# A change to a kernel

A Trainium2 kernel in Tile. Each change is traced through the code before it is run; then its result is given, and at the end why.

## The inputs

From the reference program:

~~~python
kernel_name = 'mk_adaln_ffn_d1_seqx_r4_9f8172'
~~~

The reference program's inputs, by name, type and shape:

~~~text
x: float32 [64, 64, 1024]
itok_B_8_3872: int32 [64]
L0_cond_log_dt: float32 [64]
L0_cond_C: float32 [64, 64, 2]
L0_cond_log_A_real: float32 [64, 64]
L0_cond_A_imag: float32 [64, 64]
L0_cond_D: float32 [64]
L0_ffn_A: float32 [64, 16, 1024]
L0_ffn_B: float32 [64, 1024, 16]
L0_ffn_Wr: float32 [64, 1024]
~~~

## The kernel

This version passes the check below.

~~~python
import math
from contextlib import ExitStack
import numpy as np
import concourse.bacc as bacc
import concourse.bass as bass
import concourse.tile as tile
from concourse import mybir
from concourse.bass_utils import run_bass_kernel_spmd
from concourse.masks import make_identity
F32 = mybir.dt.float32
I32 = mybir.dt.int32
AF = mybir.ActivationFunctionType
ALU = mybir.AluOpType
AX = mybir.AxisListType
PSUM = bass.MemoryType.PSUM
P = 128
NB = 64
NH = 64
L = 1024
NBLK = L // P
NS = 64
NE = 64
RANK = 16
KC = NE * RANK // P
SCALING = 2.0
HG = 8
NG = NH // HG
TOK = HG * NB
NTT = TOK // P
LB = 64
LA = L // LB
NL = LB + 2 * LA
KROW = P - 1 + L
INV2PI = 1.0 / (2.0 * math.pi)
MAGIC = 12582912.0
C1 = 6.28125
C2 = round((2.0 * math.pi - C1) * 2.0**20) / 2.0**20
C3 = float(np.float32(2.0 * math.pi - C1 - C2))
PI_IN = 3.1415925
LOG2E = 1.4426950408889634
LN2_HI = 0.693359375
LN2_LO = float(np.float32(math.log(2.0) - 0.693359375))
SPLIT = 65.0
LOWEST = -3.0e38
def constants():
    c = np.zeros((P, 3 * NL + 1 + NBLK), np.float32)
    lv = np.concatenate([np.arange(LB), LB * np.arange(LA), LB * np.arange(LA)])
    first = np.concatenate([np.ones(LB + LA), np.zeros(LA)])
    cos = np.stack([first, np.concatenate([np.zeros(LB + LA), np.ones(LA)])])
    cos = np.repeat(cos, NS, axis=0)
    c[:, :NL] = lv
    c[:, NL : 2 * NL] = 0.25 * cos
    c[:, 2 * NL : 3 * NL] = (0.5 * math.pi) * cos
    c[:NS, 3 * NL] = 1.0
    c[NS:, 3 * NL] = -1.0
    c[:, 3 * NL + 1 :] = P * np.arange(NBLK)[None, :] + np.arange(P)[:, None]
    return c
def body(ctx: ExitStack, tc, x, lens, par, dvec, at, bm, wt, cst, out):
    nc = tc.nc
    V = nc.vector
    const = ctx.enter_context(tc.tile_pool(name="const", bufs=1))
    dram = ctx.enter_context(tc.tile_pool(name="dram", bufs=1, space=bass.MemoryType.DRAM))
    xp = ctx.enter_context(tc.tile_pool(name="xp", bufs=3))
    yp = ctx.enter_context(tc.tile_pool(name="yp", bufs=2))
    tp = ctx.enter_context(tc.tile_pool(name="tp", bufs=3))
    tabp = ctx.enter_context(tc.tile_pool(name="tabp", bufs=1))
    ps_c = ctx.enter_context(tc.tile_pool(name="ps_c", bufs=2, space=PSUM))
    ps_m = ctx.enter_context(tc.tile_pool(name="ps_m", bufs=3, space=PSUM))
    ps_k = ctx.enter_context(tc.tile_pool(name="ps_k", bufs=1, space=PSUM))
    ps_s = ctx.enter_context(tc.tile_pool(name="ps_s", bufs=1, space=PSUM))
    ps_g = ctx.enter_context(tc.tile_pool(name="ps_g", bufs=1, space=PSUM))
    par_sb = const.tile([P, 5, NH], F32, tag="par", name="par_sb")
    nc.sync.dma_start(par_sb, par)
    cst_sb = const.tile([P, 3 * NL + 1 + NBLK], F32, tag="cst", name="cst_sb")
    nc.scalar.dma_start(cst_sb, cst)
    d_sb = const.tile([1, NH], F32, tag="dvec", name="d_sb")
    nc.scalar.dma_start(d_sb, dvec)
    lens_sb = const.tile([P, NB], I32, tag="lens", name="lens_sb")
    nc.scalar.dma_start(lens_sb, lens.partition_broadcast(P))
    lv, qv, bv = (cst_sb[:, i * NL : (i + 1) * NL] for i in range(3))
    sgn = cst_sb[:, 3 * NL : 3 * NL + 1]
    feat = cst_sb[:, 3 * NL + 1 :]
    ident = const.tile([P, P], F32, tag="ident", name="ident")
    make_identity(nc, ident)
    krows = dram.tile([NH, KROW], F32, tag="krows", name="krows")
    zero = const.tile([NH, P - 1], F32, tag="zero", name="zero")
    nc.gpsimd.memset(zero, 0.0)
    nc.scalar.dma_start(krows[:, : P - 1], zero)
    x_tiles = {}
    def load_x(g):
        t = xp.tile([P, HG, NBLK * NB], F32, tag="x", name=f"x_{g}")
        for i in range(0, HG, 2):
            h = g * HG + i
            nc.sync.dma_start(t[:, i : i + 2, :], x[h : h + 2].rearrange("h p c -> p h c"))
        x_tiles[g] = t
    load_x(0)
    prep_ctx = ExitStack()
    prep = prep_ctx.enter_context(tc.tile_pool(name="prep", bufs=1))
    def new(name, w=NH, dtype=F32, keep=False):
        pool = const if keep else prep
        return pool.tile([P, w], dtype, tag=f"p_{name}", name=f"p_{name}")
    def tt(o, a, b, o_):
        V.tensor_tensor(out=o, in0=a, in1=b, op=o_)
        return o
    def ts(o, a, s1, o1, s2=None, o2=None):
        if o2 is None:
            V.tensor_scalar(out=o, in0=a, scalar1=s1, scalar2=None, op0=o1)
        else:
            V.tensor_scalar(out=o, in0=a, scalar1=s1, scalar2=s2, op0=o1, op1=o2)
        return o
    def stt(o, a, s, o1, b, o2):
        V.scalar_tensor_tensor(out=o, in0=a, scalar=s, in1=b, op0=o1, op1=o2)
        return o
    def exp_parts(xin, name, w):
        xc = ts(new(name + "x", w), xin, -87.0, ALU.max, 88.0, ALU.min)
        k = ts(new(name + "k", w), xc, LOG2E, ALU.mult)
        ts(k, k, MAGIC, ALU.add, MAGIC, ALU.subtract)
        stt(xc, k, -LN2_HI, ALU.mult, xc, ALU.add)
        stt(xc, k, -LN2_LO, ALU.mult, xc, ALU.add)
        q = ts(new(name + "q", w), xc, 1.0 / math.factorial(8), ALU.mult)
        for i in range(7, 0, -1):
            stt(q, q, 1.0 / math.factorial(i), ALU.add, xc, ALU.mult)
        s = new(name + "s", w, I32)
        ts(s, k, 127.0, ALU.add, 8388608.0, ALU.mult)
        return s.bitcast(F32), q
    def reduced(o, k, xh, xl, q, b):
        if q is None:
            ts(k, xh, INV2PI, ALU.mult)
        else:
            stt(k, xh, INV2PI, ALU.mult, q, ALU.add)
        yield
        ts(k, k, MAGIC, ALU.add, MAGIC, ALU.subtract)
        yield
        stt(o, k, -C1, ALU.mult, xh, ALU.add)
        yield
        stt(o, k, -C2, ALU.mult, o, ALU.add)
        yield
        if xl is not None:
            tt(o, o, xl, ALU.add)
            yield
        if b is not None:
            tt(o, o, b, ALU.add)
            yield
        stt(o, k, -C3, ALU.mult, o, ALU.add)
        yield
        ts(o, o, PI_IN, ALU.min, -PI_IN, ALU.max)
        yield
    log_both = par_sb[:, 0:2, :].rearrange("p a h -> p (a h)")
    a_im, c_re, c_im = (par_sb[:, i, :] for i in (2, 3, 4))
    s, q = exp_parts(log_both, "e", 2 * NH)
    both = new("both", 2 * NH)
    tt(both, s, q, ALU.mult)
    tt(both, both, s, ALU.add)
    dt = both[:, :NH]
    a_re = ts(new("are"), both[:, NH:], -1.0, ALU.mult)
    dt_re = tt(new("dtre", keep=True), a_re, dt, ALU.mult)
    theta = tt(new("theta"), a_im, dt, ALU.mult)
    th_hi = new("thhi", keep=True)
    th_lo = new("thlo", keep=True)
    ts(th_hi, theta, SPLIT, ALU.mult)
    tt(th_lo, th_hi, theta, ALU.subtract)
    tt(th_hi, th_hi, th_lo, ALU.subtract)
    tt(th_lo, theta, th_hi, ALU.subtract)
    s, q = exp_parts(dt_re, "f", NH)
    em1 = tt(new("em1"), s, q, ALU.mult)
    stt(em1, s, -1.0, ALU.add, em1, ALU.add)
    r = new("r")
    for _ in reduced(r, new("rk"), theta, None, None, None):
        pass
    sin = new("sin")
    nc.scalar.activation(sin, r, AF.Sin)
    s2 = new("s2")
    nc.scalar.activation(s2, r, AF.Sin, scale=0.5)
    tt(s2, s2, s2, ALU.mult)
    ts(s2, s2, 2.0, ALU.mult)
    e_im = stt(new("eim"), em1, 1.0, ALU.add, sin, ALU.mult)
    e_re = ts(new("ere"), s2, -1.0, ALU.mult, 1.0, ALU.add)
    tt(e_re, e_re, em1, ALU.mult)
    tt(e_re, e_re, s2, ALU.subtract)
    den = tt(new("den"), a_re, a_re, ALU.mult)
    t1 = tt(new("t1"), a_im, a_im, ALU.mult)
    tt(den, den, t1, ALU.add)
    rden = new("rden")
    V.reciprocal(rden, den)
    n_re = tt(new("nre"), e_re, a_re, ALU.mult)
    tt(t1, e_im, a_im, ALU.mult)
    tt(n_re, n_re, t1, ALU.add)
    n_im = tt(new("nim"), e_im, a_re, ALU.mult)
    tt(t1, e_re, a_im, ALU.mult)
    tt(n_im, n_im, t1, ALU.subtract)
    tt(n_re, n_re, rden, ALU.mult)
    tt(n_im, n_im, rden, ALU.mult)
    alpha = tt(new("alpha", keep=True), c_re, n_re, ALU.mult)
    tt(t1, c_im, n_im, ALU.mult)
    tt(alpha, alpha, t1, ALU.subtract)
    ts(alpha, alpha, sgn, ALU.mult, 2.0, ALU.mult)
    beta = tt(new("beta", keep=True), c_re, n_im, ALU.mult)
    tt(t1, c_im, n_re, ALU.mult)
    tt(beta, beta, t1, ALU.add)
    ts(beta, beta, -2.0, ALU.mult)
    prep_ctx.close()
    gp = ctx.enter_context(tc.tile_pool(name="gp", bufs=1))
    gxp = ctx.enter_context(tc.tile_pool(name="gxp", bufs=KC))
    op = ctx.enter_context(tc.tile_pool(name="op", bufs=2))
    lens_f = const.tile([P, NB], F32, tag="lensf", name="lens_f")
    V.tensor_copy(lens_f, lens_sb)
    mask = const.tile([P, NBLK, NB], F32, tag="mask", name="mask")
    tt(mask, feat.unsqueeze(2).to_broadcast([P, NBLK, NB]),
       lens_f.unsqueeze(1).to_broadcast([P, NBLK, NB]), ALU.is_lt)
    at_sb = const.tile([P, NBLK, NE * RANK], F32, tag="at", name="at_sb")
    bm_sb = const.tile([P, KC, L], F32, tag="bm", name="bm_sb")
    wt_sb = const.tile([P, NBLK, NE], F32, tag="wt", name="wt_sb")
    def load_weights():
        nc.scalar.dma_start(wt_sb, wt)
        for i in range(0, NBLK, 2):
            nc.scalar.dma_start(at_sb[:, i : i + 2, :], at[:, i : i + 2, :])
        for i in range(0, KC, 2):
            nc.scalar.dma_start(bm_sb[:, i : i + 2, :], bm[:, i : i + 2, :])
    tabs = {}
    def tables(g):
        hs = slice(g * HG, (g + 1) * HG)
        wide = [P, HG, NL]
        def cols(c):
            return c.unsqueeze(1).to_broadcast(wide)
        def heads(c, n=NL):
            return c[:, hs].unsqueeze(2).to_broadcast([P, HG, n])
        xh = tabp.tile(wide, F32, tag="xh", name=f"xh_{g}")
        xl = tabp.tile(wide, F32, tag="xl", name=f"xl_{g}")
        k = tabp.tile(wide, F32, tag="k", name=f"k_{g}")
        tt(xh, heads(dt_re), cols(lv), ALU.mult)
        w = tabp.tile(wide, F32, tag="w", name=f"w_{g}")
        nc.scalar.activation(w, xh, AF.Exp)
        yield
        xh = tabp.tile(wide, F32, tag="xh", name=f"xh2_{g}")
        tt(xh, heads(th_hi), cols(lv), ALU.mult)
        yield
        tt(xl, heads(th_lo), cols(lv), ALU.mult)
        yield
        yield from reduced(xh, k, xh, xl, cols(qv), cols(bv))
        nc.scalar.activation(xh, xh, AF.Sin)
        tt(w, w, xh, ALU.mult)
        yield
        v = tabp.tile([P, HG, LA], F32, tag="v", name=f"v_{g}")
        v2 = tabp.tile([P, HG, LA], F32, tag="v2", name=f"v2_{g}")
        tt(v, w[:, :, LB : LB + LA], heads(alpha, LA), ALU.mult)
        yield
        tt(v2, w[:, :, LB + LA :], heads(beta, LA), ALU.mult)
        yield
        tt(v, v, v2, ALU.add)
        tabs[g] = (w, v)
    t_tiles = {}
    def conv_kernels(g):
        w, v = tabs.pop(g)
        pk = ps_k.tile([LA, HG, LB], F32, tag="pk", name=f"pk_{g}")
        for i in range(HG):
            nc.tensor.matmul(pk[:, i, :], lhsT=v[:, i, :], rhs=w[:, i, :LB], start=True, stop=True)
        ks = tabp.tile([LA, HG, LB], F32, tag="ks", name=f"ks_{g}")
        nc.scalar.copy(ks, pk)
        h0 = g * HG
        tt(ks[0:1, :, 0:1], ks[0:1, :, 0:1], d_sb[0:1, h0 : h0 + HG].unsqueeze(2), ALU.add)
        nc.sync.dma_start(
            krows[h0 : h0 + HG, P - 1 :].rearrange("h (a b) -> a h b", b=LB), ks
        )
    def load_toeplitz(h):
        t = tp.tile([P, L], F32, tag="toep", name=f"toep_{h}")
        row = krows[h : h + 1, :]
        nc.sync.dma_start(t, bass.AP(row.tensor, row.offset, [[1, P], [1, L]]))
        t_tiles[h] = t
    def conv(g, steps):
        y = yp.tile([P, NBLK, HG, NB], F32, tag="y", name=f"y_{g}")
        xt = x_tiles[g]
        for i in range(HG):
            load_toeplitz(g * HG + i)
            t = t_tiles.pop(g * HG + i)
            pc = ps_c.tile([P, NBLK, NB], F32, tag="pc", name=f"pc_{g}_{i}")
            flat = pc.rearrange("p k b -> p (k b)")
            for d in range(NBLK):
                nc.tensor.matmul(
                    flat[:, d * NB :],
                    lhsT=t[:, d * P : (d + 1) * P],
                    rhs=xt[:, i, : (NBLK - d) * NB],
                    start=(d == 0),
                    stop=(d == NBLK - 1),
                )
            tt(y[:, :, i, :], pc, mask, ALU.mult)
            for _ in range(3):
                next(steps, None)
        for _ in steps:
            pass
        return y
    def gates(g, y):
        pscore = ps_s.tile([P, NTT, NE], F32, tag="psc", name=f"psc_{g}")
        yf = y.rearrange("p k h b -> p k (h b)")
        for t in range(NTT):
            for d in range(NBLK):
                nc.tensor.matmul(
                    pscore[:, t, :],
                    lhsT=yf[:, d, t * P : (t + 1) * P],
                    rhs=wt_sb[:, d, :],
                    start=(d == 0),
                    stop=(d == NBLK - 1),
                )
        sc = gp.tile([P, NTT, NE], F32, tag="sc", name=f"sc_{g}")
        V.tensor_copy(sc, pscore)
        m1 = gp.tile([P, NTT, 8], F32, tag="m1", name=f"m1_{g}")
        m2 = gp.tile([P, NTT, 8], F32, tag="m2", name=f"m2_{g}")
        sa = gp.tile([P, NTT, NE], F32, tag="sa", name=f"sa_{g}")
        sb = gp.tile([P, NTT, NE], F32, tag="sb", name=f"sb_{g}")
        for t in range(NTT):
            V.max(out=m1[:, t, :], in_=sc[:, t, :])
        for t in range(NTT):
            V.match_replace(out=sa[:, t, :], in_to_replace=m1[:, t, :], in_values=sc[:, t, :], imm_value=LOWEST)
        for t in range(NTT):
            V.max(out=m2[:, t, :], in_=sa[:, t, :])
        for t in range(NTT):
            V.match_replace(out=sb[:, t, :], in_to_replace=m2[:, t, :], in_values=sa[:, t, :], imm_value=LOWEST)
        tt(sb, sb, sc, ALU.not_equal)
        tt(sa, sc, m1[:, :, 0:1].to_broadcast([P, NTT, NE]), ALU.subtract)
        ex = sa
        nc.scalar.activation(ex, sa, AF.Exp)
        tt(ex, ex, sb, ALU.mult)
        den = gp.tile([P, NTT], F32, tag="den", name=f"den_{g}")
        V.tensor_reduce(den, ex, AX.X, ALU.add)
        rd = gp.tile([P, NTT], F32, tag="rd", name=f"rd_{g}")
        V.reciprocal(rd, den)
        tt(ex, ex, rd.unsqueeze(2).to_broadcast([P, NTT, NE]), ALU.mult)
        pg = ps_g.tile([NE, TOK], F32, tag="pg", name=f"pg_{g}")
        for t in range(NTT):
            nc.tensor.transpose(pg[:, t * P : (t + 1) * P], ex[:, t, :], ident)
        gt = gp.tile([NE, TOK], F32, tag="gt", name=f"gt_{g}")
        nc.scalar.copy(gt, pg)
        return gt
    def spread_gates(g, gt):
        spread = []
        n = P // RANK
        for c in range(KC):
            gx = gxp.tile([P, TOK], F32, tag="gx", name=f"gx_{g}_{c}")
            nc.scalar.dma_start(
                gx, gt[c * n : (c + 1) * n, :].unsqueeze(1).to_broadcast([n, RANK, TOK])
            )
            spread.append(gx)
        return spread
    def ffn(g, y, spread):
        yf = y.rearrange("p k h b -> p k (h b)")
        for c in range(KC):
            ph = ps_m.tile([P, TOK], F32, tag="pm", name=f"ph_{g}_{c}")
            for d in range(NBLK):
                nc.tensor.matmul(
                    ph,
                    lhsT=at_sb[:, d, c * P : (c + 1) * P],
                    rhs=yf[:, d, :],
                    start=(d == 0),
                    stop=(d == NBLK - 1),
                )
            tt(spread[c], ph, spread[c], ALU.mult)
        xt = x_tiles.pop(g)
        for d in range(NBLK):
            po = ps_m.tile([P, HG, NB], F32, tag="pm", name=f"po_{g}_{d}")
            for c in range(KC):
                nc.tensor.matmul(
                    po.rearrange("p h b -> p (h b)"),
                    lhsT=bm_sb[:, c, d * P : (d + 1) * P],
                    rhs=spread[c],
                    start=(c == 0),
                    stop=(c == KC - 1),
                )
            o = op.tile([P, HG, NB], F32, tag="o", name=f"o_{g}_{d}")
            stt(o, po, SCALING, ALU.mult, xt[:, :, d * NB : (d + 1) * NB], ALU.add)
            nc.scalar.dma_start(out[g, d], o.rearrange("p h b -> p (h b)"))
    def conv_and_gates(g):
        steps = tables(g + 1) if g + 1 < NG else iter(())
        y = conv(g, steps)
        gt = gates(g, y)
        if g + 1 < NG:
            conv_kernels(g + 1)
            load_x(g + 1)
        return y, gt
    for _ in tables(0):
        pass
    conv_kernels(0)
    load_weights()
    y, gt = conv_and_gates(0)
    for g in range(NG):
        spread = spread_gates(g, gt)
        coming = conv_and_gates(g + 1) if g + 1 < NG else (None, None)
        ffn(g, y, spread)
        y, gt = coming
def kernel(x, itok_B_8_3872, L0_cond_log_dt, L0_cond_C, L0_cond_log_A_real, L0_cond_A_imag,
           L0_cond_D, L0_ffn_A, L0_ffn_B, L0_ffn_Wr):
    x, lens, log_dt, C, lar, aim, D, A, B, Wr = (
        np.asarray(v) for v in (x, itok_B_8_3872, L0_cond_log_dt, L0_cond_C, L0_cond_log_A_real,
                                L0_cond_A_imag, L0_cond_D, L0_ffn_A, L0_ffn_B, L0_ffn_Wr))
    xr = x.reshape(NB, NH, NBLK, P)[..., ::-1].transpose(1, 3, 2, 0)
    par = np.stack([np.broadcast_to(log_dt[None, :], (NS, NH)), lar.T, aim.T, C[..., 0].T, C[..., 1].T], axis=1)
    arrays = {
        "x": xr.reshape(NH, P, NBLK * NB),
        "lens": lens,
        "par": np.concatenate([par, par], axis=0),
        "dvec": D.reshape(1, NH),
        "at": A.reshape(NE * RANK, NBLK, P).transpose(2, 1, 0),
        "bm": B.transpose(0, 2, 1).reshape(KC, P, NBLK, P)[..., ::-1].reshape(KC, P, L).transpose(1, 0, 2),
        "wt": Wr.reshape(NE, NBLK, P).transpose(2, 1, 0),
        "cst": constants(),
    }
    arrays = {f"in_{k}": np.ascontiguousarray(v) for k, v in arrays.items()}
    nc = bacc.Bacc("TRN2", target_bir_lowering=False, num_devices=1)
    args = [
        nc.dram_tensor(k, v.shape, mybir.dt.from_np(v.dtype), kind="ExternalInput").ap()
        for k, v in arrays.items()
    ]
    args.append(nc.dram_tensor("out", (NG, NBLK, P, TOK), F32, kind="ExternalOutput").ap())
    with tile.TileContext(nc) as tc, ExitStack() as ctx:
        body(ctx, tc, *args)
    r = run_bass_kernel_spmd(nc, [arrays], core_ids=[0])
    got = r.results[0]["out"].reshape(NG, NBLK, P, HG, NB)[:, :, ::-1]
    return np.ascontiguousarray(got.transpose(4, 0, 3, 1, 2)).reshape(NB, NH, L)
~~~

## The check

Each version is built for the chip and then run in the instruction-level simulator with its race detector on. The run must end, and the outputs must be finite and agree with the reference within bounds. A version can fail by a data race, a semaphore race, a deadlock, NaN or inf, wrong values, a read of memory that it has not written, or a refusal by the build. The simulator fills memory that was never written with NaN and refuses most reads of bytes that still belong to an earlier tile. Tile gives a tile its slot at its first write; tiles of one tag take their slots in the order in which the code first writes them, while other ready work may be reordered; a deadlock over slots is found when the kernel is built.

## Change 1, to the kernel above

~~~diff
--- before.py
+++ after.py
@@ -82,6 +82,8 @@
     feat = cst_sb[:, 3 * NL + 1 :]
     ident = const.tile([P, P], F32, tag="ident", name="ident")
     make_identity(nc, ident)
+    two = const.tile([P, NE], F32, tag="two", name="two")
+    V.tensor_tensor(out=two, in0=ident[:, :NE], in1=ident[:, NE:], op=ALU.add)
     krows = dram.tile([NH, KROW], F32, tag="krows", name="krows")
     zero = const.tile([NH, P - 1], F32, tag="zero", name="zero")
     nc.gpsimd.memset(zero, 0.0)
@@ -289,17 +291,21 @@
             pass
         return y
     def gates(g, y):
+        yf = y.rearrange("p k h b -> p k (h b)")
+        phalf = ps_s.tile([P, TOK], F32, tag="psc", name=f"psh_{g}")
+        for d in range(NBLK):
+            o = (d % 2) * NE
+            nc.tensor.matmul(
+                phalf[o : o + NE, :], lhsT=wt_sb[:, d, :], rhs=yf[:, d, :],
+                start=(d < 2), stop=(d >= NBLK - 2),
+            )
+        sh = gp.tile([P, TOK], F32, tag="gt", name=f"sh_{g}")
+        nc.scalar.copy(sh, phalf)
         pscore = ps_s.tile([P, NTT, NE], F32, tag="psc", name=f"psc_{g}")
-        yf = y.rearrange("p k h b -> p k (h b)")
-        for t in range(NTT):
-            for d in range(NBLK):
-                nc.tensor.matmul(
-                    pscore[:, t, :],
-                    lhsT=yf[:, d, t * P : (t + 1) * P],
-                    rhs=wt_sb[:, d, :],
-                    start=(d == 0),
-                    stop=(d == NBLK - 1),
-                )
+        for t in range(NTT):
+            nc.tensor.matmul(
+                pscore[:, t, :], lhsT=sh[:, t * P : (t + 1) * P], rhs=two, start=True, stop=True
+            )
         sc = gp.tile([P, NTT, NE], F32, tag="sc", name=f"sc_{g}")
         V.tensor_copy(sc, pscore)
         m1 = gp.tile([P, NTT, 8], F32, tag="m1", name=f"m1_{g}")
~~~

### Trace

1. Hunks in order.
   - Setup: new const tile `two` [128, 64] F32, tag "two". VectorE adds the left and right halves of `ident`.
   - `gates`, removed: 4 × 8 matmuls into `pscore`, with `yf` slices stationary and `wt_sb` moving.
   - `gates`, added: `phalf` [128, 512] F32 in `ps_s`, tag "psc". Eight matmuls alternate between partitions 0–63 and 64–127. A ScalarE copy goes to `sh` [128, 512], pool `gp`, tag "gt". Four matmuls of `sh` slices against `two` go into `pscore`, tag "psc". The `yf` line moves up.

2. Legality and content of `two`. `V.tensor_tensor(out=two, in0=ident[:, :NE], in1=ident[:, NE:], op=ALU.add)` reads columns 0–63 and 64–127, both [128, 64] starting at partition 0. The inputs share a start quadrant, so the hang condition for unequal quadrants in the Trainium skill's VectorE page does not arise. Row 0 gives a one at column 0. Row 63 gives a one at column 63. Row 64 has its one at `ident` column 64, which is column 0 of the right half. Row 127 gives column 63. So `two[p, e]` is 1 exactly where p mod 64 = e. `ident` is filled by `make_identity` two lines earlier, and Tile orders that write before this read. The next VectorE work, the prep chain, touches other tiles.

3. SBUF space, in bytes per partition at the end.
   - const: par 1280, cst 297×4=1188 padded to 1216, dvec 256, lens 256, ident 512, zero 508 padded to 512, two 256, five kept prep tiles 1280, lensf 256, mask 2048, at 32768, bm 32768, wt 2048. Sum 75456.
   - xp 3×16384=49152, yp 2×16384=32768, tp 3×4096=12288.
   - tabp: 4×3072 + 2×512 + 2048 = 15360.
   - gp: sc, sa, sb 3072; m1, m2 256; den, rd 64; gt 2048. Sum 5440.
   - gxp 8×2048=16384, op 2×2048=4096.
   - Total 210944. About 208 KiB usable is 212992, leaving 2048. The growth is only the 256 of `two`, since `sh` has the same 2048 bytes per partition as `gt`. It fits.

4. PSUM space. ps_c 2 banks, ps_m 3, ps_k 1, ps_s 1, ps_g 1: eight in all. `phalf` is 512×4 = 2048 bytes, exactly one bank; `pscore` is 1024. With the tag shared, `ps_s` stays at one bank.

5. Shapes of the half-sum matmuls. `lhsT=wt_sb[:, d, :]` is [128, 64] and `rhs=yf[:, d, :]` is [128, 512], so the output is [64, 512], one bank. For d=0, `o`=0; for d=1, `o`=64; for d=4, `o`=0; for d=7, `o`=64. Is a start at partition 64 legal? The TensorE page of the Trainium skill takes the column tile from the output's start partition, with 0/32/64/96 allowed; 64 columns starting at 64 end at 127. Both operands start at row 0 with K=128, so every matmul uses the same row tile. Different column tiles may write one bank together, so no row-tile collision follows.

6. Do the two interleaved groups destroy each other's written-bits? `start=(d < 2)` is set at d=0 and d=1, and `stop` at d=6 and d=7. The Trainium skill's PSUM page makes the cleared region the bank times the quadrants written. d=0 clears quadrants 0 and 1; d=1 clears quadrants 2 and 3. d=2 then finds the bits of quadrants 0–1 set and adds; d=3 adds in 2–3; d=6 and d=7 add last. The lower half holds d=0,2,4,6 and the upper half d=1,3,5,7. The groups share no quadrant, so the suspected loss of d=0's partial sum does not occur.

7. `nc.scalar.copy(sh, phalf)` reads all 128 partitions × 512 columns. Both halves were written over all 512 columns, so nothing unwritten is read. ScalarE may read PSUM and write SBUF, and the waits are Tile's.

8. Second product. `lhsT=sh[:, t*P:(t+1)*P]` is [128, 128], `rhs=two` is [128, 64], output `pscore[:, t, :]` [128, 64]. Value: sum over p of sh[p, tok]·two[p, e] = lower[e] + upper[e], all eight blocks. Columns: t=0 takes 0–127, t=3 takes 384–511. Each t sets `start=True` in the same bank; t=1 clears t=0's bits but not its data, and nothing accumulates onto t=0 afterwards. The scores keep the layout [token, expert] that `sc` expects.

9. Do values shift enough to alter a selection? The sum is regrouped into two fp32 halves and multiplied by 1 or 0, so differences are rounding-sized. This leaves only rounding-level ties as a remote risk.

10. Slot "psc", one buffer. First-write order: phalf_0, pscore_0, phalf_1, pscore_1. pscore_0 waits for the `sh` copy, whose inputs are the eight earlier matmuls. phalf_1 waits for `V.tensor_copy(sc, pscore)` of group 0. All waits point backward in code order; no cycle.

11. Slot "gt", one buffer. Order: sh_0, gt_0, sh_1, gt_1. gt_0's write waits for the four `pscore` matmuls that read sh_0, which feed the score chain leading to gt_0. Could sh_1 overwrite gt_0 early or deadlock? gt_0's readers are the eight DMAs of `spread_gates(0, gt)`, which the loop emits before `conv_and_gates(1)`, hence before sh_1. Middle trip: sh_5 waits for the spread DMAs of group 4, which need gx slots released by `ffn(3)`, emitted earlier still. Last trip: sh_7 waits for spread of 6, needing `ffn(5)`; `ffn(6)` comes after and needs nothing from sh_7. The chain runs only backward.

12. Remaining reads. `wt_sb` is loaded by `load_weights()` before `conv_and_gates(0)`. `yf` is defined before its first use and `y` is complete after `conv`. `ident` is not overwritten, so the later transpose is unaffected.

13. Weighing: no fault followed from any step. The riskiest new access is the interleaved accumulation at partition 64 in the bank shared with partition 0; `o = (d % 2) * NE` with `start=(d < 2)` closes it, giving each group its own quadrants and own first clear. The forecast is a pass, with residual doubt in the builder's handling of a column tile at 64.

Verdict before the run: it passes the check (chance of passing: 89 in 100).

### Result

The version passed the check. It also gave the right result on a Trainium2 chip.

## Why change 1 passed

A near version was refused by the build:

~~~text
ValueError: Not enough space for pool "op" with 4 kb per partition, max_allocated=0 in MemoryType.SB. There was 3.84375 kb per partition left
  Pool allocated at kernel.py:206
  line 418, in kernel: with tile.TileContext(nc) as tc, ExitStack() as ctx:
~~~

From that version to this one:

~~~diff
--- before.py
+++ after.py
@@ -300,5 +300,5 @@
                 start=(d < 2), stop=(d >= NBLK - 2),
             )
-        sh = gp.tile([P, TOK], F32, tag="sh", name=f"sh_{g}")
+        sh = gp.tile([P, TOK], F32, tag="gt", name=f"sh_{g}")
         nc.scalar.copy(sh, phalf)
         pscore = ps_s.tile([P, NTT, NE], F32, tag="psc", name=f"psc_{g}")
~~~

The place nearest to breaking was SBUF space. `sh` is [128, 512] F32, 2048 bytes per partition, and `tag="gt"` puts it in the slot of the gate tile.

The near version gave it `tag="sh"`, which adds 2048 to `gp`. `op` then needed 4096 and found 3.84375 KiB, 3936 bytes, so it was 160 short. With the shared tag 5984 are left before `op` and 1888 after it. The rule, that tiles of one tag share slots, shows in the message together with the one differing line.

Sharing one slot also needs an order without a cycle. `sh_g` is last read by the `pscore` matmuls, on which `gt_g` depends. `gt_g` is last read by the DMAs of `spread_gates(g, gt)`, emitted before `conv_and_gates(g + 1)` writes the next `sh`.

In PSUM, `o = (d % 2) * NE` keeps the two open groups in different quadrants, and `start=(d < 2)` clears each group's own. By the Trainium skill's PSUM page, groups in different quadrants of one bank are independent. `two` then adds partitions e and e + 64, giving the full score.

The trace in hindsight. The forecast was right. Step 3 holds the deciding fact, that `sh` adds nothing because it shares the slot of `gt`; steps 6, 8 and 11 close the accumulation, the sum and the slot order.

Step 3 is false in "leaving 2048". The message gives 3936 + 2048 − 4096 = 1888. The tile sum of 210944 recounts correctly, so 160 bytes are either taken elsewhere or missing from the "about 208 KiB"; the printed lines do not show which. On that count the near version would total exactly 212992 and fit; it was refused.

Step 13 ranks the accumulation as the riskiest access, whereas the near version shows space was the tight place. The result settles its doubt about the column tile at 64, and step 9's about ties on the inputs run.

To carry over. When a change adds a scratch tile to a nearly full SBUF, check whether its tag shares an existing slot, and then that each user of that slot finishes without needing the next. For two accumulation groups open in one PSUM bank, each with its own start, check that they lie in different quadrants.
